# A change to a kernel

A Trainium2 kernel in raw Bass. Each change is traced through the code before it is run; then its result is given, and at the end why.

## The inputs

From the reference program:

~~~python
kernel_name = 'mk_cond_resid_d4_seqx_r4_a94a6c'
~~~

The reference program's inputs, by name, type and shape:

~~~text
x: float32 [4, 512, 256]
cond_8: float32 [4, 8]
L0_cond_skill_gate: float32 [8, 256, 1024]
L0_cond_skill_up: float32 [8, 256, 1024]
L0_cond_skill_down: float32 [8, 1024, 256]
L0_cond_shared_gate: float32 [256, 1024]
L0_cond_shared_up: float32 [256, 1024]
L0_cond_shared_down: float32 [1024, 256]
L1_cond_W_up: float32 [8, 512, 256]
L1_cond_b_up: float32 [8, 512]
L1_cond_W_gate: float32 [8, 512, 256]
L1_cond_b_gate: float32 [8, 512]
L1_cond_W_down: float32 [8, 256, 512]
L1_cond_b_down: float32 [8, 256]
L2_cond_weight: float32 [8, 256, 256]
L2_cond_mask: float32 [256, 256]
L2_cond_bias: float32 [256]
L3_cond_W_base: float32 [256, 256]
L3_cond_b_base: float32 [256]
L3_cond_As: float32 [8, 16, 256]
L3_cond_Bs: float32 [8, 256, 16]
~~~

## The kernel

This version passes the check below. Parts that the changes do not touch are left out, as marked.

~~~python
import numpy as np
import concourse.bass as bass
from concourse import mybir
from contextlib import ExitStack
F32 = mybir.dt.float32
F32R = mybir.dt.float32r
I32 = mybir.dt.int32
U32 = mybir.dt.uint32
ALU = mybir.AluOpType
ACT = mybir.ActivationFunctionType
AX = mybir.AxisListType
P = 128
B, S, D = 4, 512, 256
E = 8
I0 = 1024
H1 = 512
R = 16
KD = D // P
NQ = S // P
# ... lines 20 to 24 left out
W_SLOTS = 4
KIND = 2 * 3
SCALE = 1.0 / 12
# ... lines 28 to 36 stand in the diff
OUT_AT = 8
C_AT = 11
A_FROM = 9
A_SPLIT_AT = A_FROM + E + 2
# ... lines 41 to 45 left out
def first(b):
    return isinstance(b, int) and b == 0
def hiddens_before(b):
    return 0 if first(b) else b * (CH + C1) - C1
def splits_done(b, i):
    return b * (CH - 2) + i + 1
def tails_before(b):
    return b * 3 - 1 + len(PREPS) if not first(b) else len(PREPS)
def hidden_of(b, i):
    return i + (0 if first(b) or i <= L1_AFTER else C1)
# ... lines 56 to 59 left out
A_STEPS = E + 3
def product_of(b, what):
    return ("out", "c", "ca").index(what) + 1 - first(b)
def half_slot(m):
    return slice(None), (m % 4) // 2, slice((m % 2) * HALF, (m % 2 + 1) * HALF)
# ... lines 65 to 72 left out
def build(nc, t):
    ctx = ExitStack()
    with ctx:
        def sb(name, shape, dt=F32):
            return ctx.enter_context(nc.sbuf_tensor(name, shape, dt))
        def sem(name):
            return ctx.enter_context(nc.semaphore(name))
# ... lines 80 to 84 left out
        early = sb("early", [P, B * NQ * D])
        x_nat = early[:, :].rearrange("p (b q d) -> p b q d", b=B, q=NQ)
        w2_raw = early[:, :].rearrange("p (g k d) -> p g (k d)", g=E, k=KD)
        x_hi = sb("x_hi", [P, KD, B * S], F32R)
        x_lo = sb("x_lo", [P, KD, B * S], F32R)
        xs = sb("xs", [P, KD, S])
        xs_hi = sb("xs_hi", [P, KD, S], F32R)
        xs_lo = sb("xs_lo", [P, KD, S], F32R)
        hid = sb("hid", [P, 2, S])
        hid_hi = sb("hid_hi", [P, 2, S], F32R)
        hid_lo = sb("hid_lo", [P, 2, S], F32R)
        raw_up1 = sb("raw_up1", [P, KD, H1])
        raw_gate1 = sb("raw_gate1", [P, KD, H1])
        raw_down1 = sb("raw_down1", [P, C1, D])
# ... lines 99 to 103 left out
        c3 = sb("c3", [P, KD * D])
        c3_hi = sb("c3_hi", [P, KD * D], F32R)
        c3_lo = sb("c3_lo", [P, KD * D], F32R)
# ... lines 107 to 118 stand in the diff
        b3_y_lo = sb("b3_y_lo", [P, B * D], F32R)
        bias2 = sb("bias2", [P, KD])
        bias2_m = sb("bias2_m", [P, KD, B])
        bias2_rows = raw_down1[:, 2, :]
        u3 = sb("u3", [P, 1])
        u3_y = sb("u3_y", [P, B])
        u3_work = raw_down1[:, 3, :]
        bias3_b = sb("bias3_b", [B, D])
# ... lines 127 to 137 stand in the diff
        neg_max = sb("neg_max", [B, 1])
        expo = sb("expo", [B, E])
        zsum = sb("zsum", [B, 1])
        zrec = sb("zrec", [B, 1])
        prob = sb("prob", [B, E])
        top_p = sb("top_p", [B, 8])
        arg_p = sb("arg_p", [B, 8], U32)
        pick = sb("pick", [B, PICK])
        wsum = sb("wsum", [B, 1])
        wrec = sb("wrec", [B, 1])
        wnorm = sb("wnorm", [B, 2])
        wpart = sb("wpart", [B, 2])
        warm = hid[:, 0, 0:P]
# ... lines 151 to 162 stand in the diff
        tail = ctx.enter_context(nc.psum_tensor("tail", [P, KD, S], F32))
        raw_in = [sem(f"raw_in{s}") for s in range(RAW_SLOTS)]
        first_in = [sem(f"first_in{c}") for c in range(2)]
        first_down_in = [sem(f"first_down_in{c}") for c in range(2)]
        x0_in = [sem(f"x0_in{k}") for k in range(KD)]
        x_in = [None] + [sem(f"x_in{b}") for b in range(1, B)]
# ... lines 169 to 174 stand in the diff
        rows_moved = sem("rows_moved")
        last_stored = sem("last_stored")
        const_pool = sem("const_pool")
# ... lines 178 to 194 left out
        tail_ready = sem("tail_ready")
        tail_free = sem("tail_free")
        l3_f = sem("l3_f")
# ... lines 198 to 203 stand in the diff
        xs_lo_ready = sem("xs_lo_ready")
        a2_step = sem("a2_step")
        weights_f = sem("weights_f")
# ... lines 207 to 225 left out
        def batch_cols(b):
            return bass.ds(b * S, S)
# ... lines 228 to 233 left out
        def _(sp):
            def load_piece(p, after, gate, up, down):
                s, c = raw_slot(p), (2 * p) % MLP_CHUNKS
                if after is not None:
                    sp.wait_ge(split_lo, after)
                cols = slice(c * P, (c + 2) * P)
                for n, w in ((0, gate), (2, up)):
                    sp.dma_start(raw[:, s, n:n + 2, :],
                                 w.rearrange("(k p) i -> p k i", p=P)[:, :, cols]).then_inc(raw_in[s], 16)
                for c2 in range(2):
                    sp.dma_start(raw[:, s, 4:6, c2 * P:(c2 + 1) * P],
                                 down[(c + c2) * P:(c + c2 + 1) * P, :]
                                 .rearrange("p (j d) -> p j d", j=KD)).then_inc(raw_in[s], 16)
            shared = [t["L0_cond_shared_" + n] for n in ("gate", "up", "down")]
            skill = [t["L0_cond_skill_" + n] for n in ("gate", "up", "down")]
            def expert_pieces(b, n, between={}):
                e = sp.value_load(chosen[0:1, bass.ds(b * 3 + n, 1)], min_val=0, max_val=E - 1)
                rows = [w[bass.ds(e, 1)].rearrange("a r c -> (a r) c") for w in skill]
                for p in range(4 * (n + 1), 4 * (n + 2)):
                    if p % 4 in between:
                        between[p % 4]()
                    load_piece(p, splits_done(b, 2 * (p - RAW_SLOTS) + 1), *rows)
            def load_l1(e, raw1, name):
                w = t["L1_cond_" + name][bass.ds(e, 1)].rearrange("a (n j) (k q i) -> q j (a k) n i", j=32, q=4, i=32)
                for q in range(4):
# ... lines 259 to 265 stand in the diff
            for c in range(2):
                cols = slice(c * P, (c + 1) * P)
                for n, w in ((0, shared[0]), (2, shared[1])):
                    sp.dma_start(raw[:, raw_slot(0), n:n + 2, cols],
                                 w.rearrange("(k p) i -> p k i", p=P)[:, :, cols]).then_inc(first_in[c], 16)
                sp.dma_start(raw[:, raw_slot(0), 4:6, cols], shared[2][cols, :].rearrange("p (j d) -> p j d", j=KD))\
# ... lines 272 to 284 stand in the diff
                load_l1(sp.value_load(chosen[0:1, 2:3], min_val=0, max_val=E - 1), *l1_weights[n])
            expert_pieces(0, 1, {0: lambda: load_first_l1(0), 1: lambda: load_first_l1(1), 2: lambda: load_first_l1(2)})
            with sp.Fori(1, B) as b:
                for p in range(1, 4):
                    last = max(q for q in range(1, PIECES) if raw_slot(q) == raw_slot(p))
                    load_piece(p, splits_done(b - 1, 2 * last + 1), *shared)
                sp.wait_ge(turn_f, 3 * C1 * b)
                e = sp.value_load(chosen[0:1, bass.ds(b * 3 + 2, 1)], min_val=0, max_val=E - 1)
                for raw1, name in l1_weights:
                    load_l1(e, raw1, name)
                expert_pieces(b, 0)
# ... lines 296 to 321 stand in the diff
            pool.dma_start(bias2_rows, row("L2_cond_bias").broadcast_to([P, D])).then_inc(l3_in, 16)
            pool.dma_start(bias2[:, :], t["L2_cond_bias"].rearrange("(k p) -> p k", p=P),
# ... lines 324 to 330 stand in the diff
            def load_biases(b):
                e = pool.value_load(chosen[0:1, bass.ds(b * 3 + 2, 1)], min_val=0, max_val=E - 1)
                for n, name in enumerate(("b_up", "b_gate", "b_down")):
                    width = KD if n == 2 else C1
                    pool.dma_start(bias1_raw[:, n * C1:n * C1 + width], t["L1_cond_" + name][bass.ds(e, 1)]
                                   .rearrange("a (c p) -> p (a c)", p=P), allow_slow_non_contiguous=True)\
# ... lines 337 to 346 stand in the diff
                load_biases(b)
            pool.wait_ge(rows_moved, 16 * B)
        @block.scalar
        def _(act):
            def split(b, i):
# ... lines 352 to 357 left out
                if i >= 2:
                    if i - W_SLOTS >= 2:
                        wait(act, down_done, hiddens_before(b) + hidden_of(b, i - W_SLOTS) + 1)
                    elif not first(b):
                        last = max(c for c in range(CH) if c >= 2 and (c - i) % W_SLOTS == 0)
                        act.wait_ge(down_done, hiddens_before(b) - CH + last + 1)
                nc.scalar.activation(split_slots(i)[0], raw[:, raw_slot(p), :, (i % 2) * P:(i % 2 + 1) * P],
                                     ACT.Copy).then_inc(split_hi, 1)
            def activate(b, n, func, bias=None):
                act.wait_ge(a_ready, hiddens_before(b) + n + 1)
                wait(act, hid_lo_ready, hiddens_before(b) + n - 1)
                kw = {} if bias is None else {"bias": bias}
                nc.scalar.activation(hid[:, n % 2], bank_a[n % 2][:, :], func, **kw).then_inc(act_ready, 1)
            def hidden_hi(b, n):
                act.wait_ge(hid_ready, hiddens_before(b) + n + 1)
# ... lines 373 to 388 stand in the diff
            def l1_chunks(b, n0):
                for c in range(C1):
                    if c == 0:
# ... lines 392 to 394 left out
            def weights_split_hi(hi, whole, ready):
                act.wait_ge(*ready)
                nc.scalar.activation(hi[:, :], whole, ACT.Copy).then_inc(weights_hi, 1)
            def residual_hi(b, stage):
                for k in range(KD):
                    act.wait_ge(xs_ready, 4 * (b - 1) + 2 * stage + k + 1)
                    nc.scalar.activation(xs_hi[:, k], xs[:, k], ACT.Copy).then_inc(xs_hi_ready, 1)
            def second_half_highs(stage):
                for k in range(KD):
                    act.wait_ge(end_f, KD * (2 * stage + 1) + k + 1)
                    nc.scalar.activation(xs_hi[:, k, HALF:S], xs[:, k, HALF:S], ACT.Copy).then_inc(end_half1, 1)
            def last_l1():
                act.wait_ge(bias1_staged, B)
                nc.scalar.activation(spare[:, :], bias1[:, 0:1], ACT.Silu)
                for m in range(2 * C1):
# ... lines 410 to 412 left out
                    nc.scalar.activation(hid[slot], bank_a[m % 2][:, 0:HALF], ACT.Silu,
                                         bias=bias1[:, m % C1:m % C1 + 1]).then_inc(act_ready, 1)
# ... lines 415 to 418 left out
                    nc.scalar.activation(hid_hi[slot], hid[slot], ACT.Copy).then_inc(hid_hi_ready, 1)
            def batch(b, with_tail):
                for i in range(CH):
                    n = hidden_of(b, i)
                    activate(b, n, ACT.Gelu_apprx_tanh)
                    if i + SPLIT_AHEAD < CH:
                        split(b, i + SPLIT_AHEAD)
# ... lines 426 to 431 stand in the diff
                        if i == L1_AFTER:
                            l1_chunks(b, n + 1)
                        if i == X2_AT:
# ... lines 435 to 437 left out
                    if i == CA_AT:
                        weights_split_hi(ca_hi, tail[:, 1, :], (tail_ready, tails_before(b) + product_of(b, "ca")))
# ... lines 440 to 444 left out
            nc.scalar.activation(expo[:, :], logits[:, :], ACT.Exp, bias=neg_max[:, :],
                                 accum_out=zsum[:, :]).then_inc(exp_done, 1)
            def first_x_hi(k, ready):
                act.wait_ge(ready, 1)
                nc.scalar.activation(x_hi[:, k, 0:S], tail[:, k, :], ACT.Copy).then_inc(x_hi_ready, 1)
            act.wait_ge(first_in[0], 32)
            nc.scalar.activation(res_hi[:, 0, 0:4], raw[:, raw_slot(0), 0:4, 0:P], ACT.Copy).then_inc(first_hi, 1)
            first_x_hi(0, x0_turned)
            first_x_hi(1, tail_ready)
            act.wait_ge(first_down_in[0], 16)
            nc.scalar.activation(res_hi[:, 0, 4:6], raw[:, raw_slot(0), 4:6, 0:P], ACT.Copy).then_inc(split_hi, 1)
# ... lines 456 to 462 left out
        def _(dve):
            def split(b, i):
                dve.wait_ge(split_hi, splits_done(b, i))
                hi, lo = split_slots(i)
                nc.vector.tensor_tensor(lo, raw[:, raw_slot(i // 2), :, (i % 2) * P:(i % 2 + 1) * P],
                                        hi.bitcast(F32), ALU.subtract).then_inc(split_lo, 1)
            def hidden(b, n, weight=None, bias=None):
# ... lines 470 to 472 left out
                if bias is not None:
                    ins = nc.vector.scalar_tensor_tensor(tile, bank, bias, tile, ALU.add, ALU.mult)
                elif weight is not None:
                    ins = nc.vector.scalar_tensor_tensor(tile, bank, weight, tile, ALU.mult, ALU.mult)
                else:
                    ins = nc.vector.tensor_tensor(tile, bank, tile, ALU.mult)
                ins.then_inc(hid_ready, 1)
            def hidden_lo(b, n):
                dve.wait_ge(hid_hi_ready, hiddens_before(b) + n + 1)
                nc.vector.tensor_tensor(hid_lo[:, n % 2], hid[:, n % 2], hid_hi[:, n % 2].bitcast(F32),
                                        ALU.subtract).then_inc(hid_lo_ready, 1)
            def turn_chunk(b, c):
# ... lines 485 to 487 left out
                for n, block in enumerate((raw_up1[:, :, c * P:(c + 1) * P], raw_gate1[:, :, c * P:(c + 1) * P],
                                           raw_down1[:, c, :].rearrange("p (k m) -> p k m", k=KD))):
                    place = turned_w[:, 2 * n * P:2 * (n + 1) * P].rearrange("p (k m) -> p k m", k=KD)
                    nc.vector.transpose(place, block).then_inc(turn_f, 1)
            def turn_chunk_lo(b, c):
# ... lines 493 to 495 left out
                nc.vector.tensor_tensor(lo, turned_w, hi.bitcast(F32), ALU.subtract).then_inc(turn_lo, 1)
            def l1_chunks(b, n0):
                for c in range(C1):
                    if c == 0:
                        dve.wait_ge(bias1_staged, b)
                    hidden(b, n0 + c, bias=bias1[:, C1 + c:C1 + c + 1])
# ... lines 502 to 505 left out
            def stage_mine(b):
                nc.vector.tensor_copy(mine[:, :], picks[:, bass.ds(b, 1)].rearrange("p a c -> p (a c)"))\
                    .then_inc(mine_staged, 1)
            def a2_steps(b, i):
                n = i - A_FROM
                wait(dve, a2_step, b * A_STEPS + n)
                if n == 0:
                    dve.wait_ge(w2_in, 48)
                    dve.wait_ge(mine_staged, b + 1)
                    ins = nc.vector.tensor_scalar(a2[:, :], w2_raw[:, 0, :], mine[:, 5:6], None, ALU.mult)
                elif n < E:
                    ins = nc.vector.scalar_tensor_tensor(a2[:, :], w2_raw[:, n, :], mine[:, 5 + n:6 + n], a2[:, :],
                                                         ALU.mult, ALU.add)
                elif n == E:
                    ins = nc.vector.tensor_tensor(a2[:, :], a2[:, :], mask_nat[:, :], ALU.mult)
                else:
                    for k in range(KD):
                        block_k = a2[:, k * D + k * P:k * D + (k + 1) * P]
                        ins = nc.vector.tensor_tensor(block_k, block_k, ident[:, :], ALU.add)
# ... lines 525 to 527 left out
            def c3_sum(b):
                dve.wait_ge(tail_ready, tails_before(b) + product_of(b, "c"))
                nc.vector.tensor_tensor(c3[:, :], tail[:, 0, :], base_t[:, :, :].rearrange("p k d -> p (k d)"), ALU.add)\
                    .then_inc(weights_f, 1)
            def weights_split_lo(b, n, hi, lo, whole):
                dve.wait_ge(weights_hi, 3 * b + n)
                nc.vector.tensor_tensor(lo[:, :], whole, hi[:, :].bitcast(F32), ALU.subtract).then_inc(weights_lo, 1)
            def residual_lo(b, stage):
                for k in range(KD):
                    dve.wait_ge(xs_hi_ready, 4 * (b - 1) + 2 * stage + k + 1)
                    nc.vector.tensor_tensor(xs_lo[:, k], xs[:, k], xs_hi[:, k].bitcast(F32), ALU.subtract)\
                        .then_inc(xs_lo_ready, 1)
            def x_sum(b):
                for k in range(KD):
                    cols = batch_cols(b)
                    nc.vector.tensor_tensor(xs[:, k], x_lo[:, k, cols].bitcast(F32), x_hi[:, k, cols].bitcast(F32),
                                            ALU.add).then_inc(xsum_ready, 1)
            def x1(b):
                dve.wait_ge(down_done, hiddens_before(b))
                dve.wait_ge(xsum_ready, 2 * b)
                for k in range(KD):
                    nc.vector.tensor_tensor(xs[:, k], out0[:, k, :], xs[:, k], ALU.add).then_inc(xs_ready, 1)
                residual_lo(b, 0)
            def x2(b, n_last):
                dve.wait_ge(down_done, hiddens_before(b) + n_last + 1)
                for k in range(KD):
                    nc.vector.scalar_tensor_tensor(xs[:, k], tail[:, k, :], bias1[:, 2 * C1 + k:2 * C1 + k + 1],
                                                   xs[:, k], ALU.add, ALU.add).then_inc(xs_ready, 1)
                residual_lo(b, 1)
            def output_rows(b, q, tiles, sums):
                row = bias_all[:, bass.ds(b - 1, 1)].broadcast_to([P, tiles, D])
# ... lines 559 to 564 stand in the diff
                    output_rows(b, 2 * h, 2, tail[:, h, :])
            def half(tensor, k, h):
                return tensor[:, k, h * HALF:(h + 1) * HALF]
            def end_sum(stage, h, k, products, out):
                if stage == 0:
                    return nc.vector.tensor_tensor(out, half(products, k, h), half(xs, k, h), ALU.add)
                return nc.vector.scalar_tensor_tensor(out, half(products, k, h), bias1[:, 2 * C1 + k:2 * C1 + k + 1],
                                                      half(xs, k, h), ALU.add, ALU.add)
# ... lines 573 to 576 left out
            def end_floats(stage, h, products, done=None):
                for k in range(KD):
                    if done:
                        dve.wait_ge(*done[k])
                    end_sum(stage, h, k, products, half(xs, k, h)).then_inc(end_f, 1)
            def end_lows(stage, h):
                for k in range(KD):
# ... lines 584 to 588 left out
                    nc.vector.tensor_tensor(half(xs_lo, k, h), half(xs, k, h), half(xs_hi, k, h).bitcast(F32),
                                            ALU.subtract).then_inc(end_lo, 1)
            def last_tail():
                first_down = ((down_done, hiddens_before(B) + C1),) * 2
                meanwhile = {0: lambda: end_floats(0, 1, out0), 1: lambda: end_lows(0, 1),
                             5: lambda: end_highs(1, tail, first_down), 6: lambda: end_lows(1, 0)}
                for m in range(2 * C1):
# ... lines 596 to 598 left out
                    nc.vector.scalar_tensor_tensor(hid[slot], bank_b[m % 2][:, 0:HALF], bias1[:, C1 + c:C1 + c + 1],
                                                   hid[slot], ALU.add, ALU.mult).then_inc(hid_ready, 1)
# ... lines 601 to 603 left out
                    nc.vector.tensor_tensor(hid_lo[slot], hid[slot], hid_hi[slot].bitcast(F32), ALU.subtract)\
                        .then_inc(hid_lo_ready, 1)
                    if m == C1 + 1:
                        end_floats(1, 0, tail)
# ... lines 608 to 610 left out
                for n, (q, tiles, sums) in enumerate(((0, 2, bank_a[0][:, :]), (2, 1, bank_a[1][:, 0:D]),
                                                      (3, 1, bank_b[1][:, 0:D]))):
                    dve.wait_ge(end_rows, n + 1)
                    output_rows(B, q, tiles, sums)
            steps = [0]
            def chain(ins):
                steps[0] += 1
# ... lines 618 to 664 stand in the diff
                ins.then_inc(l3_f, 1)
            def l3_operand_lo():
                dve.wait_ge(l3_hi, 2)
                nc.vector.tensor_tensor(b3_y_lo[:, :], b3_y, b3_y_hi[:, :].bitcast(F32), ALU.subtract).then_inc(l3_lo, 1)
# ... lines 669 to 673 left out
            def route_maximum():
                dve.wait_ge(cond_in, 16)
                step(nc.vector.max(top_l[:, :], logits[:, :]))
                step(nc.vector.max_index(arg_l[:, :], top_l[:, :], logits[:, :]))
                step(nc.vector.tensor_scalar(neg_max[:, :], top_l[:, 0:1], -1.0, None, ALU.mult))
            def route_top2():
                dve.wait_ge(exp_done, 1)
                step(nc.vector.reciprocal(zrec[:, :], zsum[:, :]))
                step(nc.vector.tensor_scalar(prob[:, :], expo[:, :], zrec[:, 0:1], None, ALU.mult))
                step(nc.vector.max(top_p[:, :], prob[:, :]))
                step(nc.vector.max_index(arg_p[:, :], top_p[:, :], prob[:, :]))
                step(nc.vector.tensor_tensor(wsum[:, :], top_p[:, 0:1], top_p[:, 1:2], ALU.add))
            def route_shares():
                step(nc.vector.reciprocal(wrec[:, :], wsum[:, :]))
                step(nc.vector.tensor_scalar(wnorm[:, :], top_p[:, 0:2], wrec[:, 0:1], None, ALU.mult))
                step(nc.vector.tensor_scalar(wpart[:, :], wnorm[:, :], SCALE, None, ALU.mult))
                nc.vector.tensor_copy(pick[:, 2:4], arg_p[:, 0:2])
                nc.vector.tensor_copy(pick[:, 4:5], arg_l[:, 0:1])
# ... lines 692 to 698 stand in the diff
            def batch(b, with_tail):
                for i in range(CH):
                    n = hidden_of(b, i)
# ... lines 702 to 706 left out
                        split(b, i + SPLIT_AHEAD)
                    hidden_lo(b, n)
                    if first(b) and i == 0:
# ... lines 710 to 715 stand in the diff
                        l3_operand_lo()
                    if with_tail:
                        if i == 0:
                            x1(b)
                            weights_split_lo(b - 1, 3, ca_hi, ca_lo, tail[:, 1, :])
                            stage_mine(b)
# ... lines 722 to 731 left out
                    if A_FROM <= i <= A_FROM + E + 1:
# ... lines 733 to 742 left out
            nc.vector.memset(ones[:, :], 1.0).then_inc(const_dve, 1)
            route_maximum()
            route_top2()
            def first_x_lo(k):
                dve.wait_ge(x_hi_ready, k + 1)
                return nc.vector.tensor_tensor(x_lo[:, k, 0:S], tail[:, k, :], x_hi[:, k, 0:S].bitcast(F32), ALU.subtract)
            dve.wait_ge(first_hi, 1)
            nc.vector.tensor_tensor(res_lo[:, 0, 0:4], raw[:, raw_slot(0), 0:4, 0:P], res_hi[:, 0, 0:4].bitcast(F32),
                                    ALU.subtract).then_inc(first_lo, 1)
            first_x_lo(0)
            first_x_lo(1).then_inc(tail_free, 1)
            dve.wait_ge(split_hi, 1)
            nc.vector.tensor_tensor(res_lo[:, 0, 4:6], raw[:, raw_slot(0), 4:6, 0:P], res_hi[:, 0, 4:6].bitcast(F32),
                                    ALU.subtract).then_inc(split_lo, 1)
# ... lines 757 to 765 left out
            weights_split_lo(B - 1, 3, ca_hi, ca_lo, tail[:, 1, :])
# ... lines 767 to 769 left out
        def _(pe):
# ... lines 771 to 791 left out
            def wait_pair_free(b, pair):
                if pair >= 2 or not first(b):
                    pe.wait_ge(hid_ready, hiddens_before(b) + pair - 1)
            def first_gate_up():
                (hi, lo), cols = split_slots(0), slice(0, S)
                banks = ((bank_a[0][:, :], 0), (bank_b[0][:, :], 2))
                pe.wait_ge(first_hi, 1)
                for k in range(KD):
                    pe.wait_ge(x_hi_ready, k + 1)
# ... lines 801 to 806 left out
                pe.wait_ge(tail_free, 1)
# ... lines 808 to 811 left out
            def l0_gate_up(b, i):
                if first(b) and i == 0:
                    return first_gate_up()
                if i >= 2 or first(b):
                    pe.wait_ge(split_lo, splits_done(b, i))
# ... lines 817 to 840 left out
            def c_product(b):
                if first(b):
                    pe.wait_ge(tail_free, len(PREPS))
# ... lines 844 to 846 left out
                for k in range(KD):
                    rows, cols = slice(k * P, (k + 1) * P), bass.ds(b * D, D)
                    ins = product(tail[:, 0, k * D:(k + 1) * D], a3_hi[:, rows], a3_lo[:, rows],
                                  b3_y_hi[:, cols], b3_y_lo[:, cols], True, True)
                ins.then_inc(tail_ready, 1)
            def ca_product(b):
                pe.wait_ge(weights_lo, 3 * b + 2)
                for j in range(KD):
                    for k in range(KD):
                        rows = slice(k * D + j * P, k * D + (j + 1) * P)
                        cols = slice(k * D, (k + 1) * D)
                        ins = product(tail[:, 1, j * D:(j + 1) * D], a2_hi[:, rows], a2_lo[:, rows],
                                      c3_hi[:, cols], c3_lo[:, cols], k == 0, k == KD - 1)
                ins.then_inc(tail_ready, 1)
            def x4_tiles(tiles, bank_of):
                for q in tiles:
                    rows = slice(q * P, (q + 1) * P)
                    for k in range(KD):
                        cols = slice(k * D, (k + 1) * D)
                        ins = product(bank_of(q), xs_hi[:, k, rows], xs_lo[:, k, rows], ca_hi[:, cols], ca_lo[:, cols],
                                      k == 0, k == KD - 1)
                return ins
            def x4(b):
                pe.wait_ge(xs_lo_ready, 4 * (b - 1) + 4)
                x4_tiles(range(NQ), lambda q: tail[:, q // 2, (q % 2) * D:(q % 2 + 1) * D]).then_inc(tail_ready, 1)
            def last_tail():
# ... lines 873 to 888 left out
                def gate_up_half(m):
                    h, c = m // C1, m % C1
                    cols = slice(h * HALF, (h + 1) * HALF)
                    pe.wait_ge(end_lo, KD * (h + 1))
                    for bank, n, done, left in ((bank_a, 0, a_ready, act_ready), (bank_b, 2, b_ready, hid_ready)):
                        pe.wait_ge(left, hiddens_before(B) + m - 1)
                        for k in range(KD):
                            ins = product(bank[m % 2][:, 0:HALF], w1_hi[:, c, n + k], w1_lo[:, c, n + k],
                                          xs_hi[:, k, cols], xs_lo[:, k, cols], k == 0, k == KD - 1)
                        ins.then_inc(done, 1)
                def down_half(m):
                    h, c = m // C1, m % C1
                    cols, slot = slice(h * HALF, (h + 1) * HALF), half_slot(m)
                    pe.wait_ge(hid_lo_ready, hiddens_before(B) + m + 1)
                    for j in range(KD):
                        ins = product((tail, out0)[h][:, j, cols], w1_hi[:, c, 4 + j], w1_lo[:, c, 4 + j],
# ... lines 905 to 908 left out
                def last_x4():
                    tiles = ((bank_a[1][:, 0:D], 2), (bank_b[1][:, 0:D], 3))
                    rows = lambda q: slice(q * P, (q + 1) * P)
                    for k in range(KD):
                        cols = slice(k * D, (k + 1) * D)
                        pe.wait_ge(end_half1, KD + k + 1)
                        for bank, q in tiles:
                            nc.tensor.matmul(bank, xs_hi[:, k, rows(q)], ca_hi[:, cols], start=k == 0, stop=False)
                            nc.tensor.matmul(bank, xs_hi[:, k, rows(q)], ca_lo[:, cols], start=False, stop=False)
                    pe.wait_ge(end_lo, 4 * KD)
                    for bank, q in tiles:
                        for k in range(KD):
                            ins = nc.tensor.matmul(bank, xs_lo[:, k, rows(q)], ca_hi[:, k * D:(k + 1) * D],
# ... lines 922 to 937 left out
                last_x4()
            def prep(what):
# ... lines 940 to 975 stand in the diff
                        ins = nc.tensor.matmul(rows, bias2_m[:, k], base_t[:, k], start=False, stop=k == KD - 1)
                ins.then_inc(tail_ready, 1)
            def batch(b, with_tail):
                for i in range(CH):
                    l0_gate_up(b, i)
                    if first(b) and i in PREP_AT:
                        prep(PREP_AT[i])
# ... lines 983 to 985 left out
                    elif with_tail and i == X2_AT:
# ... lines 987 to 1004 left out
            def warm_up(times):
                for _ in range(times):
# ... lines 1007 to 1015 stand in the diff
                batch(b, True)
            last_down_banks()
            last_tail()
INPUTS = ["x", "cond_8", "L0_cond_skill_gate", "L0_cond_skill_up", "L0_cond_skill_down", "L0_cond_shared_gate",
          "L0_cond_shared_up", "L0_cond_shared_down", "L1_cond_W_up", "L1_cond_b_up", "L1_cond_W_gate",
          "L1_cond_b_gate", "L1_cond_W_down", "L1_cond_b_down", "L2_cond_weight", "L2_cond_mask", "L2_cond_bias",
          "L3_cond_W_base", "L3_cond_b_base", "L3_cond_As", "L3_cond_Bs"]
def kernel(**inputs):
# ... lines 1024 to 1029 left out
    for name in INPUTS:
        a = np.ascontiguousarray(inputs[name])
        arrays[f"in_{name}"] = a
        tensors[name] = nc.dram_tensor(f"in_{name}", a.shape, mybir.dt.from_np(a.dtype), kind="ExternalInput").ap()
    tensors["out"] = nc.dram_tensor("out_x4", (B, S, D), mybir.dt.float32, kind="ExternalOutput").ap()
# ... lines 1035 to 1037 left out
~~~

## The check

Each version is built for the chip and then run in the instruction-level simulator with its race detector on. The run must end, and the outputs must be finite and agree with the reference within bounds. A version can fail by a data race, a semaphore race, a deadlock, NaN or inf, wrong values, a read of memory that it has not written, or a refusal by the build. The simulator fills memory that was never written with NaN and refuses most reads of bytes that still belong to an earlier tile.

## Change 1, to the kernel above

~~~diff
--- before.py
+++ after.py
@@ -28,9 +28,13 @@
 LORA_SCALE = 32.0 / R
 PICK = 5 + E
 HALF = S // 2
-PREP_AT = {2: ("route",), 3: ("x", 1), 4: ("x", 2), 5: ("x", 3), 6: ("turn",), 8: ("bias",), 9: ("rows",)}
-PREPS = [("x", 0)] + [PREP_AT[i] for i in sorted(PREP_AT)]
-L3_OPERAND_AT = 7
+PREP_AT = {2: "route", 8: "bias"}
+PREPS = ["x"] + [PREP_AT[i] for i in sorted(PREP_AT)]
+X_TURN_AT = {2: 1, 3: 2, 5: 3}
+X_HI_AT = {3: 1, 4: 2, 6: 3}
+X_LO_AT = {4: 1, 5: 2, 7: 3}
+L3_TURN_AT = 6
+L3_OPERAND_AT = 9
 L3_LO_AT = 10
 L1_AFTER = 5
 X2_AT = L1_AFTER + 1
@@ -107,12 +111,12 @@
         ca_hi = sb("ca_hi", [P, KD * D], F32R)
         ca_lo = sb("ca_lo", [P, KD * D], F32R)
         mask_nat = sb("mask_nat", [P, KD * D])
-        base_nat = raw_gate1[:, 0, :].rearrange("p (k d) -> p k d", k=KD)
+        base_raw = raw_gate1[:, 0, :]
         base_t = sb("base_t", [P, KD, D])
         a3 = raw_down1[:, 0, :]
         a3_hi = sb("a3_hi", [P, D], F32R)
         a3_lo = sb("a3_lo", [P, D], F32R)
-        b3_nat = raw_down1[:, 1, :].rearrange("p (k e r) -> p k e r", k=KD, e=E)
+        b3_raw = raw_down1[:, 1, :]
         b3_t = sb("b3_t", [P, D])
         b3_y = raw_up1[:, :, :].rearrange("p k h -> p (k h)")
         b3_y_hi = sb("b3_y_hi", [P, B * D], F32R)
@@ -127,11 +131,12 @@
         bias_row = sb("bias_row", [B, D])
         bias_all = sb("bias_all", [P, B, D])
         out_sb = sb("out_sb", [P, NQ, D])
-        bias_diag = out_sb[0:B, :, :]
+        x_turned = {1: xs[:, :, :].rearrange("p k s -> p (k s)"),
+                    2: out_sb[:, :, :].rearrange("p q d -> p (q d)"),
+                    3: xs[:, :, :].rearrange("p k s -> p (k s)")}
         turned_w = out_sb[:, :, :].rearrange("p q d -> p (q d)")[:, 0:KIND * P]
         ident = sb("ident", [P, P])
         ones = sb("ones", [B, P])
-        expand = sb("expand", [E, P])
         logits = sb("logits", [B, E])
         top_l = sb("top_l", [B, 8])
         arg_l = sb("arg_l", [B, 8], U32)
@@ -151,12 +156,13 @@
         pick_diag = sb("pick_diag", [B, B, PICK])
         picks = sb("picks", [P, B, PICK])
         chosen = sb("chosen", [1, B * 3], I32)
-        cond_t = sb("cond_t", [E, B])
+        y_rows = sb("y_rows", [P, B])
         y_lora = sb("y_lora", [P, B])
         bias1_raw = sb("bias1_raw", [P, 2 * C1 + KD])
         bias1 = sb("bias1", [P, 2 * C1 + KD])
         spare = sb("spare", [P, 1])
         mine = sb("mine", [P, PICK])
+        bias_dram = nc.dram_tensor("bias_rows", (B, D), F32, kind="Internal").ap()
         bank_a = [ctx.enter_context(nc.psum_tensor(f"bank_a{n}", [P, S], F32)) for n in range(2)]
         bank_b = [ctx.enter_context(nc.psum_tensor(f"bank_b{n}", [P, S], F32)) for n in range(2)]
         out0 = ctx.enter_context(nc.psum_tensor("out0", [P, KD, S], F32))
@@ -169,6 +175,12 @@
         cond_in = sem("cond_in")
         w2_in = sem("w2_in")
         turn_in = sem("turn_in")
+        y_in = sem("y_in")
+        bias_rows_out = sem("bias_rows_out")
+        bias_rows_in = sem("bias_rows_in")
+        x_turn = sem("x_turn")
+        l3_turn = sem("l3_turn")
+        bias_row_ready = sem("bias_row_ready")
         l3_in = sem("l3_in")
         w1_in = sem("w1_in")
         bias1_in = sem("bias1_in")
@@ -198,6 +210,7 @@
         l3_lo = sem("l3_lo")
         l3_hi = sem("l3_hi")
         x_hi_ready = sem("x_hi_ready")
+        x_lo_ready = sem("x_lo_ready")
         xsum_ready = sem("xsum_ready")
         xs_ready = sem("xs_ready")
         xs_hi_ready = sem("xs_hi_ready")
@@ -259,7 +272,12 @@
                     sp.dma_start(raw1[32 * q:32 * (q + 1)].rearrange("j k (n i) -> j k n i", i=32), w[q])\
                         .then_inc(w1_in, 16)
             l1_weights = ((raw_gate1, "W_gate"), (raw_down1, "W_down"), (raw_up1, "W_up"))
-            x_rows = t["x"].rearrange("b (p q) d -> b p q d", q=NQ)
+            x_rows = t["x"].rearrange("b (q p) d -> b p q d", q=NQ)
+            def load_x(b):
+                blocks = t["x"][b].rearrange("(n j) (k q i) -> q j k n i", j=32, q=4, i=32)
+                for q in range(4):
+                    sp.dma_start(early[32 * q:32 * (q + 1), b * NQ * D:(b + 1) * NQ * D]
+                                 .rearrange("j (k n i) -> j k n i", k=KD, i=32), blocks[q]).then_inc(x_in[b], 16)
             for k in range(KD):
                 cols = slice(k * P, (k + 1) * P)
                 sp.dma_start(x_nat[:, 0, :, cols], x_rows[0][:, :, cols]).then_inc(x0_in[k], 16)
@@ -272,13 +290,13 @@
                   .then_inc(first_down_in[c], 16)
             load_piece(1, None, *shared)
             load_piece(2, None, *shared)
+            load_piece(3, splits_done(0, 1), *shared)
             for b in range(1, B):
-                sp.dma_start(x_nat[:, b], x_rows[b]).then_inc(x_in[b], 16)
-            load_piece(3, splits_done(0, 1), *shared)
+                load_x(b)
             sp.wait_ge(chosen_ready, 1)
             expert_pieces(0, 0)
-            free = ((tail_ready, PREPS.index(("turn",)) + 1),
-                    (tail_free, PREPS.index(("bias",)) + 1),
+            free = ((l3_turn, 2),
+                    (tail_free, PREPS.index("bias") + 1),
                     (l3_lo, 1))
             def load_first_l1(n):
                 sp.wait_ge(*free[n])
@@ -296,26 +314,29 @@
                 expert_pieces(b, 1)
             for h in range(2):
                 sp.wait_ge(out_ready, 2 * (B - 1) + 1 + 2 * h)
-                sp.dma_start(t["out"][B - 1].rearrange("(p q) d -> p q d", q=NQ)[:, 2 * h:2 * h + 2],
+                sp.dma_start(t["out"][B - 1].rearrange("(q p) d -> p q d", q=NQ)[:, 2 * h:2 * h + 2],
                              out_sb[:, 2 * h:2 * h + 2, :]).then_inc(last_stored, 16)
             sp.wait_ge(last_stored, 32)
         @block.gpsimd
         def _(pool):
             pool.dma_start(logits[:, :], t["cond_8"]).then_inc(cond_in, 16)
             nc.gpsimd.memset(ident[:, :], 0.0).then_inc(const_pool, 1)
-            nc.gpsimd.memset(expand[:, :], 1.0).then_inc(const_pool, 1)
-            pool.wait_ge(const_pool, 2)
+            pool.wait_ge(const_pool, 1)
             nc.gpsimd.affine_select(out=ident[:, :], in_=ident[:, :], compare_op=ALU.not_equal, fill=1.0, base=0,
                                     pattern=[[-1, P]], channel_multiplier=1).then_inc(const_pool, 1)
-            nc.gpsimd.affine_select(out=expand[:, :], in_=expand[:, :], compare_op=ALU.is_ge, fill=0.0, base=0,
-                                    pattern=[[1, P]], channel_multiplier=-R).then_inc(const_pool, 1)
-            pool.wait_ge(const_pool, 4)
-            nc.gpsimd.affine_select(out=expand[:, :], in_=expand[:, :], compare_op=ALU.is_ge, fill=0.0, base=R - 1,
-                                    pattern=[[-1, P]], channel_multiplier=R).then_inc(const_pool, 1)
-            pool.dma_start(base_nat, t["L3_cond_W_base"].rearrange("(k p) d -> p k d", p=P)).then_inc(turn_in, 16)
-            for k in range(KD):
-                pool.dma_start(b3_nat[:, k], t["L3_cond_Bs"][:, k * P:(k + 1) * P, :].rearrange("e o r -> o e r"))\
+            base_blocks = t["L3_cond_W_base"].rearrange("(n j) (k q i) -> q j k n i", j=32, q=4, i=32)
+            b3_blocks = t["L3_cond_Bs"].rearrange("(q e) (n j) r -> q e j n r", q=4, j=32)
+            for q in range(4):
+                rows = slice(32 * q, 32 * (q + 1))
+                pool.dma_start(base_raw[rows].rearrange("j (k n i) -> j k n i", k=KD, i=32), base_blocks[q])\
                     .then_inc(turn_in, 16)
+                for e in range(2):
+                    pool.dma_start(b3_raw[rows].rearrange("j (n e r) -> j n e r", e=2, r=R)[:, :, e, :], b3_blocks[q, e])\
+                        .then_inc(turn_in, 16)
+            for e in range(E):
+                pool.dma_start(y_rows[e * R:(e + 1) * R, :],
+                               t["cond_8"][:, e:e + 1].rearrange("b e -> e b").broadcast_to([R, B]),
+                               allow_slow_non_contiguous=True).then_inc(y_in, 16)
             pool.dma_start(a3, t["L3_cond_As"].rearrange("e r c -> (e r) c")).then_inc(l3_in, 16)
             row = lambda name: t[name].rearrange("(a n) -> a n", a=1)
             pool.dma_start(bias3_b[:, :], row("L3_cond_b_base").broadcast_to([B, D])).then_inc(rows_moved, 16)
@@ -324,7 +345,8 @@
                            allow_slow_non_contiguous=True).then_inc(l3_in, 16)
             pool.dma_start(mask_nat[:, :].rearrange("p (k d) -> p k d", k=KD),
                            t["L2_cond_mask"].rearrange("(k p) d -> p k d", p=P)).then_inc(w2_in, 16)
-            pool.wait_ge(tail_ready, PREPS.index(("x", B - 1)) + 1)
+            pool.wait_ge(tail_ready, PREPS.index("x") + 1)
+            pool.wait_ge(x_turn, B - 1)
             for k in range(KD):
                 pool.dma_start(w2_raw[:, :, k * D:(k + 1) * D],
                                t["L2_cond_weight"][:, k * P:(k + 1) * P, :].rearrange("g p d -> p g d")).then_inc(w2_in, 16)
@@ -337,10 +359,15 @@
                         .then_inc(bias1_in, 16)
             def store(b):
                 pool.wait_ge(out_ready, 2 * (b + 1))
-                pool.dma_start(t["out"][bass.ds(b, 1)].rearrange("a (p q) d -> p (a q) d", q=NQ),
+                pool.dma_start(t["out"][bass.ds(b, 1)].rearrange("a (q p) d -> p (a q) d", q=NQ),
                                out_sb[:, :, :]).then_inc(rows_moved, 16)
             pool.wait_ge(chosen_ready, 1)
             load_biases(0)
+            pool.wait_ge(bias_row_ready, 1)
+            pool.dma_start(bias_dram, bias_row[:, :]).then_inc(bias_rows_out, 16)
+            pool.wait_ge(bias_rows_out, 16)
+            pool.dma_start(bias_all[:, :, :].rearrange("p b d -> p (b d)"),
+                           bias_dram.rearrange("(a b) d -> a (b d)", a=1).broadcast_to([P, B * D])).then_inc(bias_rows_in, 16)
             with pool.Fori(1, B) as b:
                 store(b - 1)
                 pool.wait_ge(bias1_staged, b)
@@ -373,16 +400,15 @@
                 wait(act, down_done, hiddens_before(b) + n - 1)
                 nc.scalar.activation(hid_hi[:, n % 2], hid[:, n % 2], ACT.Copy).then_inc(hid_hi_ready, 1)
             def prep_hi(what):
-                if what[0] == "x":
-                    act.wait_ge(tail_ready, PREPS.index(what) + 1)
-                    for k in range(KD):
-                        nc.scalar.activation(x_hi[:, k, batch_cols(what[1])], tail[:, k, :], ACT.Copy)\
-                            .then_inc(x_hi_ready, 1)
-                if what[0] == "bias":
+                if what == "bias":
                     act.wait_ge(l3_in, 48)
                     nc.scalar.activation(a3_hi[:, :], a3, ACT.Copy).then_inc(l3_hi, 1)
                     act.wait_ge(l3_f, 1)
                     nc.scalar.activation(b3_y_hi[:, :], b3_y, ACT.Copy).then_inc(l3_hi, 1)
+            def later_x_hi(b):
+                act.wait_ge(x_turn, b)
+                nc.scalar.activation(x_hi[:, :, b * S:(b + 1) * S], x_turned[b].rearrange("p (k s) -> p k s", k=KD), ACT.Copy)\
+                    .then_inc(x_hi_ready, 1)
             def turn_chunk_hi(b, c):
                 act.wait_ge(turn_f, 3 * (C1 * b + c + 1))
                 nc.scalar.activation(w1_hi[:, c].rearrange("p n m -> p (n m)"), turned_w, ACT.Copy).then_inc(turn_hi, 1)
@@ -426,6 +452,8 @@
                     hidden_hi(b, n)
                     if first(b) and i in PREP_AT:
                         prep_hi(PREP_AT[i])
+                    if first(b) and i in X_HI_AT:
+                        later_x_hi(X_HI_AT[i])
                     if with_tail:
                         if i == 0:
                             residual_hi(b, 0)
@@ -559,6 +587,7 @@
                 nc.vector.tensor_tensor(out_sb[:, q:q + tiles], sums.rearrange("p (q d) -> p q d", q=tiles), row,
                                         ALU.add).then_inc(out_ready, 1)
             def output(b):
+                dve.wait_ge(bias_rows_in, 16)
                 dve.wait_ge(tail_ready, tails_before(b) + product_of(b, "out"))
                 dve.wait_ge(rows_moved, 16 * b)
                 for h in range(2):
@@ -618,47 +647,45 @@
                 ins.then_inc(prep_step, 1)
                 dve.wait_ge(prep_step, steps[0])
             def prep(what):
-                use = PREPS.index(what)
-                if what[0] != "x":
-                    dve.wait_ge(tail_ready, use + 1)
-                if what[0] == "x":
-                    for k in range(KD):
-                        cols = batch_cols(what[1])
-                        dve.wait_ge(x_hi_ready, 2 * what[1] + k + 1)
-                        ins = nc.vector.tensor_tensor(x_lo[:, k, cols], tail[:, k, :], x_hi[:, k, cols].bitcast(F32),
-                                                      ALU.subtract)
-                elif what[0] == "route":
+                dve.wait_ge(tail_ready, PREPS.index(what) + 1)
+                if what == "route":
                     sums = tail[:, 0, 0:B * PICK]
                     nc.vector.tensor_copy(chosen[0:1, :].rearrange("p (b n) -> p b n", n=3),
                                           sums[0:1, :].rearrange("p (b n) -> p b n", n=PICK)[:, :, 2:5])\
                         .then_inc(chosen_ready, 1)
-                    chain(nc.vector.tensor_copy(picks[:, :, :].rearrange("p b n -> p (b n)"), sums))
-                    stage_mine(0)
-                    ins = nc.vector.tensor_copy(cond_t[:, :], tail[0:E, 1, 0:B])
-                elif what[0] == "turn":
-                    nc.vector.tensor_scalar(y_lora[:, :], tail[:, 0, D:D + B], LORA_SCALE, None, ALU.mult)
-                    nc.vector.tensor_copy(b3_t[:, :], tail[:, 0, 0:D])
-                    chain(nc.vector.tensor_copy(base_t[:, :, :].rearrange("p k d -> p (k d)"), tail[:, 1, :]))
-                    for k in range(KD):
-                        block_k = base_t[:, k, k * P:(k + 1) * P]
-                        nc.vector.tensor_tensor(block_k, block_k, ident[:, :], ALU.add)
-                    dve.wait_ge(l3_in, 48)
-                    chain(nc.vector.tensor_tensor_reduce(out=u3_work, in0=a3, in1=bias2_rows, scale=1.0,
-                                                         scalar=0.0, op0=ALU.mult, op1=ALU.add, accum_out=u3[:, :]))
-                    nc.vector.tensor_scalar(u3_y[:, :], y_lora[:, :], u3[:, 0:1], None, ALU.mult)
-                    ins = nc.vector.tensor_copy(bias2_m[:, :, :], bias2[:, :].unsqueeze(2).broadcast_to([P, KD, B]))
-                elif what[0] == "rows":
-                    flat = bias_all[:, :, :].rearrange("p b d -> p (b d)")
-                    nc.vector.tensor_copy(flat[:, 0:S], tail[:, 0, :])
-                    ins = nc.vector.tensor_copy(flat[:, S:2 * S], tail[:, 1, :])
+                    ins = nc.vector.tensor_copy(picks[:, :, :].rearrange("p b n -> p (b n)"), sums)
                 else:
                     dve.wait_ge(rows_moved, 16)
-                    chain(nc.vector.tensor_tensor(bias_row[:, :], tail[0:B, 0, 0:D], bias3_b[:, :], ALU.add))
-                    nc.vector.tensor_tensor(bias_diag, bias_row[:, :].unsqueeze(1).broadcast_to([B, B, D]),
-                                            ident[0:B, 0:B].unsqueeze(2).broadcast_to([B, B, D]), ALU.mult)
+                    nc.vector.tensor_tensor(bias_row[:, :], tail[0:B, 0, 0:D], bias3_b[:, :], ALU.add)\
+                        .then_inc(bias_row_ready, 1)
                     dve.wait_ge(l3_hi, 1)
                     ins = nc.vector.tensor_tensor(a3_lo[:, :], a3, a3_hi[:, :].bitcast(F32), ALU.subtract)
                 ins.then_inc(tail_free, 1)
+            def x_turn_blocks(b):
+                dve.wait_ge(x_in[b], 64)
+                nc.vector.transpose(x_turned[b], early[:, b * NQ * D:(b + 1) * NQ * D]).then_inc(x_turn, 1)
+            def later_x_lo(b):
+                dve.wait_ge(x_turn, b)
+                dve.wait_ge(x_hi_ready, KD + b)
+                cols = slice(b * S, (b + 1) * S)
+                nc.vector.tensor_tensor(x_lo[:, :, cols], x_turned[b].rearrange("p (k s) -> p k s", k=KD),
+                                        x_hi[:, :, cols].bitcast(F32), ALU.subtract).then_inc(x_lo_ready, 1)
+            def l3_turn_blocks():
+                dve.wait_ge(turn_in, 192)
+                nc.vector.transpose(base_t[:, :, :].rearrange("p k d -> p (k d)"), base_raw).then_inc(l3_turn, 1)
+                nc.vector.transpose(b3_t[:, :], b3_raw).then_inc(l3_turn, 1)
+                dve.wait_ge(y_in, 16 * E)
+                chain(nc.vector.tensor_scalar(y_lora[:, :], y_rows[:, :], LORA_SCALE, None, ALU.mult))
+                dve.wait_ge(l3_turn, 2)
+                for k in range(KD):
+                    block_k = base_t[:, k, k * P:(k + 1) * P]
+                    nc.vector.tensor_tensor(block_k, block_k, ident[:, :], ALU.add)
+                dve.wait_ge(l3_in, 48)
+                chain(nc.vector.tensor_tensor_reduce(out=u3_work, in0=a3, in1=bias2_rows, scale=1.0,
+                                                     scalar=0.0, op0=ALU.mult, op1=ALU.add, accum_out=u3[:, :]))
+                nc.vector.tensor_scalar(u3_y[:, :], y_lora[:, :], u3[:, 0:1], None, ALU.mult)
+                nc.vector.tensor_copy(bias2_m[:, :, :], bias2[:, :].unsqueeze(2).broadcast_to([P, KD, B]))\
+                    .then_inc(l3_turn, 1)
             def l3_operand():
                 for b in range(B):
                     ins = nc.vector.tensor_scalar(b3_y[:, b * D:(b + 1) * D], b3_t[:, :], y_lora[:, b:b + 1], None, ALU.mult)
@@ -692,7 +719,7 @@
                 nc.vector.tensor_copy(pick[:, 5:PICK], logits[:, :])
                 step(nc.vector.scalar_tensor_tensor(pick[:, 0:2], wnorm[:, :], 1.0 - SCALE, wpart[:, :],
                                                     ALU.mult, ALU.add))
-                dve.wait_ge(const_pool, 3)
+                dve.wait_ge(const_pool, 2)
                 step(nc.vector.tensor_tensor(pick_diag[:, :, :], pick[:, :].unsqueeze(1).broadcast_to([B, B, PICK]),
                                              ident[0:B, 0:B].unsqueeze(2).broadcast_to([B, B, PICK]), ALU.mult))
                 assert route_steps[0] == ROUTE_STEPS, route_steps
@@ -710,6 +737,15 @@
                         route_shares()
                     if first(b) and i in PREP_AT:
                         prep(PREP_AT[i])
+                        if PREP_AT[i] == "route":
+                            dve.wait_ge(tail_free, PREPS.index("route") + 1)
+                            stage_mine(0)
+                    if first(b) and i in X_LO_AT:
+                        later_x_lo(X_LO_AT[i])
+                    if first(b) and i in X_TURN_AT:
+                        x_turn_blocks(X_TURN_AT[i])
+                    if first(b) and i == L3_TURN_AT:
+                        l3_turn_blocks()
                     if first(b) and i == L3_OPERAND_AT:
                         l3_operand()
                     if first(b) and i == L3_LO_AT:
@@ -940,36 +976,19 @@
                 use = PREPS.index(what)
                 wait(pe, tail_free, use)
                 one = lambda out, lhs, rhs: nc.tensor.matmul(out, lhs, rhs, start=True, stop=True)
-                if what[0] == "x":
-                    b = what[1]
-                    if b:
-                        pe.wait_ge(x_in[b], 16)
+                if what == "x":
                     for k in range(KD):
-                        if b == 0:
-                            pe.wait_ge(x0_in[k], 16)
+                        pe.wait_ge(x0_in[k], 16)
                         for q in range(NQ):
-                            ins = nc.tensor.transpose(tail[:, k, q * P:(q + 1) * P], x_nat[:, b, q, k * P:(k + 1) * P],
+                            ins = nc.tensor.transpose(tail[:, k, q * P:(q + 1) * P], x_nat[:, 0, q, k * P:(k + 1) * P],
                                                       ident[:, :])
-                        if b == 0 and k == 0:
+                        if k == 0:
                             ins.then_inc(x0_turned, 1)
-                elif what[0] == "route":
+                elif what == "route":
                     pe.wait_ge(route_step, ROUTE_STEPS)
-                    one(tail[:, 0, 0:B * PICK], ones[:, :], pick_diag[:, :, :].rearrange("p b n -> p (b n)"))
-                    ins = one(tail[0:E, 1, 0:B], logits[:, :], ident[0:B, 0:B])
-                elif what[0] == "turn":
-                    one(tail[:, 0, D:D + B], expand[:, :], cond_t[:, :])
-                    pe.wait_ge(turn_in, 48)
-                    for j in range(KD):
-                        nc.tensor.transpose(tail[:, 0, j * P:(j + 1) * P], b3_nat[:, j].rearrange("o e r -> o (e r)"),
-                                            ident[:, :])
-                    for k in range(KD):
-                        for j in range(KD):
-                            ins = nc.tensor.transpose(tail[:, 1, (k * KD + j) * P:(k * KD + j + 1) * P],
-                                                      base_nat[:, j, k * P:(k + 1) * P], ident[:, :])
-                elif what[0] == "rows":
-                    for n in range(2):
-                        ins = one(tail[:, n, :], ones[:, :], bias_diag[:, 2 * n:2 * n + 2].rearrange("p b d -> p (b d)"))
+                    ins = one(tail[:, 0, 0:B * PICK], ones[:, :], pick_diag[:, :, :].rearrange("p b n -> p (b n)"))
                 else:
+                    pe.wait_ge(l3_turn, 3)
                     rows = tail[0:B, 0, 0:D]
                     nc.tensor.matmul(rows, u3_y[:, :], b3_t[:, :], start=True, stop=False)
                     for k in range(KD):
@@ -1007,9 +1026,9 @@
                     nc.tensor.matmul(out0[:, 0, 0:P], warm, warm, start=True, stop=True)
             pe.wait_ge(warm_ready, 1)
             warm_up(WARM[0])
-            pe.wait_ge(const_pool, 5)
+            pe.wait_ge(const_pool, 2)
             pe.wait_ge(const_dve, 1)
-            prep(("x", 0))
+            prep("x")
             warm_up(WARM[1])
             batch(0, False)
             with pe.Fori(1, B) as b:
~~~

### Trace

1. The hunks, in order.
- Constants: `PREP_AT` shrinks to `{2: "route", 8: "bias"}`, `PREPS` to three entries. `X_TURN_AT`, `X_HI_AT`, `X_LO_AT` and `L3_TURN_AT = 6` are new. `L3_OPERAND_AT` goes from 7 to 9; `L3_LO_AT` stays 10.
- Buffers: `base_raw`, `b3_raw`, `x_turned` (in `xs`, `out_sb`, `xs`), `y_rows`, `bias_dram`. `expand`, `cond_t`, `bias_diag` go.
- Semaphores: `y_in`, `bias_rows_out`, `bias_rows_in`, `x_turn`, `l3_turn`, `bias_row_ready`, `x_lo_ready`.
- SP: x row order, `load_x`, piece 3 before the x loads, new `free` tuple, new output order.
- Pool: fewer constants, block loads of base and Bs, `y_rows` loads, w2 waits on `x_turn`, bias round trip through DRAM.
- ACT: `prep_hi` keeps bias only; `later_x_hi` added.
- DVE: `output` waits `bias_rows_in`; `prep` is cut; `x_turn_blocks`, `later_x_lo`, `l3_turn_blocks` are added; `const_pool` wait is 2; batch placement changes.
- PE: x prep only for batch 0; route prep shortened; `const_pool` wait is 2.

2. x layout. `load_x` puts `x[n*32+j, k*128+q*32+i]` at partition `32q+j`, column `k*512+n*32+i`. The Trainium skill says that the VectorE transpose works on independent 32×32 blocks. The block swap gives partition `32q+i`, column `k*512+n*32+j`, so partition is feature and column is row `s`. Batch 0 with `(q p)` gives column `q*128+p` for row `q*128+p`. The stores use `(q p)` also. Values agree.

3. x counts. Each batch has four loads, so `x_in[b]` reaches 64 as awaited. `x_hi_ready` is 2 after batch 0, then 3, 4, 5; `later_x_lo` waits `KD + b` = 3, 4, 5. ACT at i=3 needs the transpose DVE issues at i=2, at i=4 the one from 3, at i=6 the one from 5. All producers sit in an earlier iteration, so these close.

4. Does transpose 3 overwrite `xs` while batch 1 is still read? It runs at i=5. `later_x_lo(1)` at i=4 already waited `x_hi_ready` 3, which ends ACT's read, and its own read is covered at i=5 by the wait of `hidden_lo(0, 5)` for `hid_hi_ready` 6, which ACT raises only after `hid_ready` 6 from `hidden(0, 5)`, a DVE instruction behind that read. Nothing waits on `x_lo_ready`, but PE in batch 1 waits `hid_ready` of later DVE instructions in `wait_pair_free`. The left-out call of `x_sum(0)` also writes `xs`; its place is not visible.

5. w2 load into `early`. Pool waits `tail_ready` 1 (batch 0 read by PE) and `x_turn` 3 (batches 1 to 3 read by DVE). The overwrite is covered.

6. Base and Bs. base lands as `base[n*32+j, k*128+q*32+i]` at column `k*256+n*32+i`; transposed it is `base_t[d, k, row]`, as the old PE path gave. `Bs[2q+e, n*32+j, r]` becomes partition `(2q+e)*16+r`, column `o`. `turn_in` receives 4*(1+2)*16 = 192, matching the wait. `y_in` receives 8*16 = 128 = `16 * E`. `y_rows` holds `cond_8[b, e]` on the 16 partitions of e, as the old `expand` matmul gave.

7. Constants and route. `const_pool` is 1 after the memset, 2 after the select; all waits are 1 or 2. PE route waits `tail_free` 1; DVE's `picks` copy makes it 2, and `stage_mine(0)` waits for 2. Closed.

8. L1 loads. `raw_gate1` is released by `l3_turn` 2, after base was transposed. `raw_down1` is released by `tail_free` 3, after `a3_lo` and everything in `l3_turn_blocks`. `raw_up1` is released by `l3_lo` 1. The guards name the right last readers.

9. The moved operand step. Can ACT's wait inside `prep_hi("bias")` still be met? ACT in batch 0 does, per i, `activate`, `split`, `hidden_hi(b, n)`, then `if first(b) and i in PREP_AT: prep_hi(PREP_AT[i])`. At i=8 that is `act.wait_ge(l3_in, 48)`, the `a3_hi` copy, then `act.wait_ge(l3_f, 1)`. `l3_in` gets 48 from three loads. `l3_f` comes from `l3_operand`, whose end is `ins.then_inc(l3_f, 1)`.

10. DVE runs `if first(b) and i == L3_OPERAND_AT: l3_operand()`, now i=9. In the same iteration, before it, stands `hidden_lo(b, n)` with `dve.wait_ge(hid_hi_ready, hiddens_before(b) + n + 1)`. For b=0, `hidden_of(0, 9)` is 9 and `hiddens_before(0)` is 0, so the wait is for 10.

11. Who raises `hid_hi_ready` to 10? In batch 0, ACT's `hidden_hi(0, n)` adds one per i: nine after i=8. The tenth is in ACT's iteration 9, behind `prep_hi("bias")`. ACT sits at `l3_f` ≥ 1 with `l3_f` at 0; DVE sits at or before `hid_hi_ready` ≥ 10 with the value 9. Neither can move.

12. Could another `l3_f` increment free ACT? The printed code has only the one in `l3_operand`, called only at i=9 in DVE. The old values close the cycle the other way: operand at 7, ACT's wait at 8, so DVE had issued it earlier. Engine timing does not matter, since each queue's own program order holds the wait in front.

13. Does DVE first reach its iteration 8? Its bias prep there waits `tail_ready` 3 from PE, which waits `l3_turn` 3 (DVE i=6) and `tail_free` 2; then `rows_moved` 16 and `l3_hi` 1, which ACT gives before its own stall. It passes, and DVE stops in iteration 9.

14. DRAM round trip of the bias: `bias_rows_out` 16 orders write before read, and `output` waits `bias_rows_in`. No hazard shows there.

15. Weighing: no printed race, count error or layout error is met before i=8 of batch 0. The cycle ACT `l3_f` → DVE `l3_operand` → DVE `hid_hi_ready` 10 → ACT `hidden_hi(0, 9)` is certain on every schedule. The forecast is a run that stops with ACT and DVE waiting on each other.

Verdict before the run: it deadlocks (chance of passing: 3 in 100).

### Result

The version deadlocked.

~~~text
DeadlockException: Deadlock detected!
simulate(): machine quiescent with 18 timeline(s) still parked — deadlock:
  Core 0: DVE waits for ACT, ACT waits for DVE.
  The program has branches, so an instruction said to be still to come may never run.
  Core 0: DVE is stuck at I-1525 (EventSemaphore, just before kernel.py:504): act_ready (Sem136) is 9 and must be >= 10. ACT I-790 (Activation, kernel.py:397) would add 1, but comes 2 instructions after I-787, where ACT is stuck; 50 more instructions would add to it.
  Core 0: ACT is stuck at I-787 (Activation, kernel.py:407): l3_f (Sem146) is 0 and must be >= 1. DVE I-1534 (TensorScalarPtr, kernel.py:691) would add 1, but comes 7 instructions after I-1525, where DVE is stuc
~~~

## Trying a fix

Step 11 found this cycle. ACT is parked in `prep_hi("bias")` with `l3_f` 0 of 1; DVE is parked with `act_ready` 9 of 10, the wait for chunk 9 that precedes step 10's `hidden_lo`. `L3_OPERAND_AT = 9` sets it off; the operand must precede that wait.

~~~diff
--- before.py
+++ after.py
@@ -35,5 +35,5 @@
 X_LO_AT = {4: 1, 5: 2, 7: 3}
 L3_TURN_AT = 6
-L3_OPERAND_AT = 9
+L3_OPERAND_AT = 7
 L3_LO_AT = 10
 L1_AFTER = 5
~~~

At 7 DVE issues `l3_operand` before anything that depends on ACT's bias step at 8, so `l3_f` reaches 1. Its inputs `b3_t` and `y_lora` are written at 6 and already awaited through `l3_turn` 2 and `chain`; `b3_y` lies in `raw_up1`, still guarded by `l3_lo`. No count changes. The remaining risk is a fault after batch 0's chunk 9 that the stall hid, such as the left-out place of `x_sum`, which writes `xs`. Chance of passing: 84 in 100.

The patched version passed the check.

The run confirms that the `l3_f` cycle is gone and that no second fault hid behind it; the patched version was not run on a chip. The patch cures the fault and gives up the later place of the operand. "The operand must precede that wait" is too strong: by the printed order, ACT's `b3_y_hi` copy could instead move behind `hidden_hi(0, 9)`; no run tried that.

## Why change 1 failed

The deciding rule comes from the code: each engine meets its waits in program order, so an increment that stands behind a wait cannot help to satisfy it. Before the change, the operand stood one DVE iteration ahead of the one in which ACT waits for it. The Trainium skill calls the ScalarE and VectorE queues strict FIFO and names unsatisfiable semaphore waits as a cause of hangs, so a chip would hang too (not run).

The trace in hindsight. Steps 9 to 12 decided it, finding the cycle through iteration 9. Step 15 names the return edge as "DVE `hid_hi_ready` 10 → ACT `hidden_hi(0, 9)`"; the wait actually blocking is the one on `act_ready`, owed by `activate(0, 9)`, earlier in the same iteration. Step 11 had allowed for this with "at or before". Step 4 left the place of `x_sum(0)` open, on left-out lines; the failing run does not settle it, but the patched version keeps those lines and passes. The same pass covers, for the simulator, the turned layouts, the L1 load guards and the bias round trip of steps 2, 6, 8 and 14.

To carry over. When a producer step is moved to another loop iteration, compare its new iteration with the one in which the other engine waits for its semaphore. Then check whether any wait ahead of the producer needs work that stands behind that engine's wait.
